# A change to a kernel

A Trainium2 kernel in raw Bass. Each change is traced through the code before it is run; then its result is given, and at the end why.

## The inputs

From the reference program:

~~~python
kernel_name = 'mk_adj_preln_d2_adj_r2_9c2e24'
_drawn_inputs = setup_inputs
def setup_inputs(seed: int=0):
    np.random.seed(seed)
    _w = jnp.asarray
    def _rec_inputs():
        import jax
        import jax.numpy as jnp
        _gk = jax.random.key(seed)
        x = -0.0005207 + 1.001 * jax.random.normal(jax.random.fold_in(_gk, 1), (4096, 128), jnp.float32)
        _w = (1.0 + jnp.arange(4096, dtype=jnp.float32)) ** (-0.5)
        _w = _w / _w.mean()
        _pij = jnp.clip(0.00390625 * _w[:, None] * _w[None, :], 0.0, 1.0)
        _a = jax.random.uniform(jax.random.fold_in(_gk, 2), (4096, 4096)) < _pij
        _a = jnp.logical_or(_a, jnp.eye(4096, dtype=bool))
        _af = _a.astype(jnp.float32)
        _af = _af * jax.random.uniform(jax.random.fold_in(_gk, 3), (4096, 4096), jnp.float32, 0.05, 1)
        adj = _af
        return (x, adj)
    x, adj = _rec_inputs()
    def _L0_gnn_setup():
        import jax, jax.numpy as jnp
        import numpy as np
        N = 4096
        D_IN = 128
        D_OUT = 128
        key = jax.random.key(seed)
        k1, k2, k3 = jax.random.split(key, 3)
        input = jax.random.normal(k1, (N, D_IN), dtype=jnp.float32)
        adjacencyMatrix = jax.random.uniform(k2, (N, N), dtype=jnp.float32)
        W = jax.random.normal(k3, (D_OUT, D_IN), dtype=jnp.float32) * (1.0 / np.sqrt(D_IN))
        return {'input': input, 'adjacencyMatrix': adjacencyMatrix, 'W': W}
    _L0_gnn_all = _L0_gnn_setup()
    _L0_gnn_in = {k: v for k, v in _L0_gnn_all.items() if k in ('W',)}
    del _L0_gnn_all
    def _L1_gnn_setup():
        import jax, jax.numpy as jnp
        import numpy as np
        N = 10000
        D = 128
        F = 128
        K = F // 8
        key = jax.random.key(seed)
        k1, k2, k3, k4, k5 = jax.random.split(key, 5)
        h = jax.random.normal(k1, (N, D), dtype=jnp.float32)
        adj = jax.random.uniform(k2, (N, N), dtype=jnp.float32)
        W1 = jax.random.normal(k3, (D, K), dtype=jnp.float32) * 0.05
        W2 = jax.random.normal(k4, (K, D, F), dtype=jnp.float32) * 0.05
        b = jax.random.normal(k5, (K, F), dtype=jnp.float32) * 0.05
        return {'h': h, 'adj': adj, 'W1': W1, 'W2': W2, 'b': b}
    _L1_gnn_all = _L1_gnn_setup()
    _L1_gnn_in = {k: v for k, v in _L1_gnn_all.items() if k in ('W1', 'W2', 'b')}
    del _L1_gnn_all
    return {'x': x, 'adj': adj, 'L0_gnn_W': _L0_gnn_in['W'], 'L1_gnn_W1': _L1_gnn_in['W1'], 'L1_gnn_W2': _L1_gnn_in['W2'], 'L1_gnn_b': _L1_gnn_in['b']}
def setup_inputs(seed=0):
    import zlib
    import numpy as np
    out = dict(_drawn_inputs(seed))
    spreads = {}
    factors = {}
    for name, (base, spread) in spreads.items():
        noise = np.random.default_rng([zlib.crc32(name.encode()), seed]).standard_normal(out[name].shape)
        drawn = base * np.exp(spread * noise) if base else spread * noise
        out[name] = jnp.asarray(drawn.astype(out[name].dtype))
    for name, factor in factors.items():
        out[name] = (out[name] * factor).astype(out[name].dtype)
    return out
~~~

## The kernel

This version passes the check below. Parts that the changes do not touch are left out, as marked.

~~~python
from contextlib import ExitStack
import concourse.bass as bass
from concourse import mybir
P = 128
ALU = mybir.AluOpType
ACT = mybir.ActivationFunctionType
F32 = mybir.dt.float32
F32R = mybir.dt.float32r
class Steps:
    def __init__(self, sem, base=0):
        self.sem, self.base, self.n = sem, base, 0
    def inc(self, instruction):
        instruction.then_inc(self.sem, 1)
        self.n += 1
    def wait(self, eng):
        eng.wait_ge(self.sem, self.base + self.n)
def two_graph_layers(nc, x_in, adj, adj_t, w_t, w1, w2, b, out):
    N, F = x_in.shape
    K = w1.shape[1]
    T = N // P
# ... lines 21 to 32 stand in the diff
            return ctx.enter_context(nc.sbuf_tensor(name, shape, dtype))
        def sem(name):
            return ctx.enter_context(nc.semaphore(name))
# ... lines 36 to 44 stand in the diff
        w1_raw = sb("w1_raw", [P, K])
        bs = sb("bs", [K, F])
        ident = sb("ident", [P, P])
        ones = sb("ones", [P, 2])
        eps = sb("eps", [P, 1])
        zero = sb("zero", [P, 1])
        stats = sb("stats", [P, T, 6])
        tmp = sb("tmp", [P, 5, T])
        ln = sb("ln", [P, T, 2])
        natsum = sb("natsum", [P, T])
        rows = sb("rows", [P, T])
        root = sb("root", [P, T])
        dnew = sb("dnew", [P, 2])
        deg = sb("deg", [P, T])
        coef = sb("coef", [P, 2, 2])
# ... lines 60 to 101 stand in the diff
        s_part = sem("part_block_ready")
        s_strip_read = sem("strip_read_by_vector")
        s_tail = sem("tail_product_ready")
        s_tail_added = sem("tail_added")
        s_rowps = sem("rowsum_in_psum")
        s_rows = sem("rowsum_ready")
        s_root = sem("root_ready")
# ... lines 109 to 114 stand in the diff
        s_evac = sem("propagated_out_of_psum_by_scalar")
        s_evacv = sem("propagated_out_of_psum_by_vector")
        s_pg = sem("propagated_group_copied")
        s_y = sem("y_ready")
        s_x1 = sem("x1_ready")
        s_passed = sem("scalar_wait_passed")
        s_var2 = sem("variance2_ready")
        s_std2 = sem("std2_ready")
        s_ln2 = sem("ln2_ready")
        s_h2 = sem("h2_ready")
        s_tr = sem("h2_transposed")
        s_h2t = sem("h2t_copied")
        s_nodeps = sem("node_in_psum")
        s_node = sem("node_copied")
        s_node_t = sem("node_t_copied")
        s_prod = sem("mix_products_ready")
        s_bank = [sem(f"mix_bank_read{q}") for q in range(Q)]
        s_pool = sem("pool_steps")
        s_sum = sem("tile_sums_read")
        s_mixed = sem("mixed_ready")
        s_w_split = sem("weights_hi_ready")
        s_w_lo = sem("weights_lo_ready")
        s_h2t_lo = sem("h2t_lo_ready")
        s_hi = sem("unit_hi_ready")
        s_lo = sem("unit_lo_ready")
        s_pass = sem("pool_wait_passed")
        s_um = sem("unit_multiplied")
        s_relu = sem("chunk_activated")
        s_back = sem("chunk_transposed_back")
        s_res = sem("chunk_result_ready")
        s_out = sem("result_stored")
        block = ctx.enter_context(nc.Block())
# ... lines 147 to 170 stand in the diff
            sp.wait_ge(s_step, T)
            sp.wait_ge(s_strip_read, T)
            for u in range(NU):
                load_unit(0, u)
            with sp.Fori(1, NC) as c:
                for u in range(NU):
                    sp.wait_ge(s_lo, c * NU + (u + 1 - NU))
                    load_unit(c, u)
            sp.wait_ge(s_out, 16 * NC)
        @block.gpsimd
        def _(pool):
            nc.gpsimd.memset(eps[:, :], EPS).then_inc(s_const, 1)
            nc.gpsimd.memset(zero[:, :], 0.0).then_inc(s_const, 1)
            nc.gpsimd.memset(w1_hi[:, K:P].bitcast(F32), 0.0).then_inc(s_const, 1)
            nc.gpsimd.memset(w1_lo[:, K:P].bitcast(F32), 0.0).then_inc(s_const, 1)
            nc.gpsimd.memset(ones[:, :], 1.0).then_inc(s_const, 1)
            nc.gpsimd.memset(ident[:, :], 0.0).then_inc(s_const, 1)
            pool.wait_ge(s_const, 6)
            nc.gpsimd.affine_select(out=ident[:, :], in_=ident[:, :], compare_op=ALU.not_equal, fill=1.0, base=0,
                                    pattern=[[-1, P]], channel_multiplier=1).then_inc(s_const, 1)
            def merge(g, t, step):
                idx = g * G + t
                p, a = prods[:, t, :], accs[:, t, :]
                pool.wait_ge(s_bank[Q - 1], idx + 1)
                if len(scalar_banks(t)) > 1:
                    pool.wait_ge(s_bank[1], idx + 1)
                    step.inc(nc.gpsimd.tensor_tensor(a, a, p[:, CH:2 * CH], ALU.add))
                    step.wait(pool)
                step.inc(nc.gpsimd.tensor_tensor(a[:, 0:2 * F], a[:, 0:2 * F], a[:, 2 * F:4 * F], ALU.add))
                step.wait(pool)
                step.inc(nc.gpsimd.tensor_tensor(a[:, 0:F], a[:, 0:F], a[:, F:2 * F], ALU.add))
                pool.wait_ge(step.sem, step.base + step.n)
                pool.sem_inc(s_pass, 1)
                dst = bass.ds(g * CH + t * P, P)
                step.inc(nc.gpsimd.tensor_copy(mixed_hi[:, dst], a[:, 0:F]))
                pool.wait_ge(step.sem, step.base + step.n)
                pool.sem_inc(s_pass, 1)
                nc.gpsimd.tensor_tensor(mixed_lo[:, dst], a[:, 0:F], mixed_hi[:, dst].bitcast(F32),
                                        ALU.subtract).then_inc(s_mixed, 1)
            with pool.Fori(0, NC) as g:
                per = sum(2 + len(scalar_banks(t)) for t in range(G))
                step = Steps(s_pool, g * per)
                for t in range(G):
                    merge(g, t, step)
                assert step.n == per
        @block.scalar
        def _(act):
# ... lines 218 to 232 stand in the diff
                nc.scalar.activation(root[:, k:k + 1], rows[:, k:k + 1], ACT.Sqrt,
                                     bias=zero[:, 0:1]).then_inc(s_root, 1)
                act.wait_ge(s_coef, k + 1)
                if k >= 2:
# ... lines 237 to 261 stand in the diff
                nc.scalar.activation(tmp[:, 0, 0:G], tmp[:, 4, 0:G], ACT.Sqrt, bias=zero[:, 0:1]).then_inc(s_std2, 1)
            def normed(g, first=False):
                if not first:
                    act.wait_ge(s_tr, g)
                pass_wait(s_ln2, g + 1)
                for t in range(G):
                    nc.scalar.activation(tile(h2, t), at(xs, g * CH + t * P, P), ACT.Relu, scale=ln2[:, t, 0:1],
                                         bias=ln2[:, t, 1:2]).then_inc(s_h2, 1)
            def high_part(g, par, slot_used=True):
                act.wait_ge(s_tr, g + 1)
                if slot_used:
                    act.wait_ge(s_prod, (g - 1) * (Q * G))
                nc.scalar.activation(h2_hi[:, par, :], ps_t[:, :], ACT.Copy).then_inc(s_h2t, 1)
            def copy_node_t(g):
                pass_wait(s_nodeps, g + 1)
                nc.scalar.activation(node_t[:, bass.ds(g * CH, CH)], ps_node_t[0:K, :], ACT.Copy).then_inc(s_node_t, 1)
            def products(g, par, t, first=False):
                idx = g * G + t
                if not first:
                    act.wait_ge(s_mixed, idx - G + 1)
                act.wait_ge(s_node, g + 1)
                for q in scalar_banks(t):
                    act.wait_ge(s_prod, g * (Q * G) + (t * Q + q + 1))
                    for kk in range(KQ):
                        k = q * KQ + kk
                        ins = nc.scalar.activation(prods[:, t, k * F:(k + 1) * F], mix_bank(q, t)[:, kk * F:(kk + 1) * F],
                                                   ACT.Copy, scale=node[:, par, t * K + k:t * K + k + 1])
                    ins.then_inc(s_bank[q], 1)
            def group(g, par, first=False, more=2, slot_used=True):
                if more > 1:
                    copy_group(g + 2)
                products(g, par, 0, first)
                if more > 0:
                    normed(g + 1)
                products(g, par, 1, first)
                if more > 0:
                    high_part(g + 1, 1 - par, slot_used)
                products(g, par, 2, first)
                if more > 1:
                    std(g + 2)
# ... lines 302 to 314 stand in the diff
                group(it * 2, 0)
                group(it * 2 + 1, 1)
            group(NC - 2, 0, more=1)
            group(NC - 1, 1, more=0)
            act.wait_ge(s_prod, Q * T)
            def activate(c, h):
                act.wait_ge(s_um, c * NU + NU)
                nc.scalar.activation(act2[:, h, :], ps[h][:, :], ACT.Relu).then_inc(s_relu, 1)
            def store(c):
                act.wait_ge(s_res, c + 1)
                act.dma_start(out.rearrange("(t p) f -> p t f", p=P)[:, bass.ds(c * G, G), :],
                              at(xs, c * CH, CH).rearrange("p (t f) -> p t f", f=F)).then_inc(s_out, 16)
            def chunk(c, h, first=False):
                for u in range(NU):
                    if not (first and u < 2):
                        act.wait_ge(s_um, c * NU + (u - 1))
                    act.wait_ge(s_unit[u], c * 16 + 16)
                    nc.scalar.activation(adj_hi[:, u % 2, :], unit[u], ACT.Copy).then_inc(s_hi, 1)
# ... lines 333 to 338 left out
            with act.Fori(1, NC // 2) as it:
                chunk(it * 2, 0)
                chunk(it * 2 + 1, 1)
            activate(NC - 1, 1)
            store(NC - 1)
        @block.vector
        def _(dve):
            v = Steps(s_v)
            def then(instruction, step):
                step.inc(instruction)
                step.wait(dve)
            def variance(st, n, step):
                total, gap, sq, var = tmp[:, 1, 0:n], tmp[:, 2, 0:n], tmp[:, 3, 0:n], tmp[:, 4, 0:n]
                step.inc(nc.vector.tensor_tensor(total, st[:, 0:n, 1], st[:, 0:n, 4], ALU.add))
                step.inc(nc.vector.tensor_tensor(gap, st[:, 0:n, 1], st[:, 0:n, 4], ALU.subtract))
                then(nc.vector.tensor_tensor(sq, st[:, 0:n, 2], st[:, 0:n, 5], ALU.add), step)
                then(nc.vector.tensor_scalar(sq, sq, 1.0 / F, EPS, ALU.mult, ALU.add), step)
                then(nc.vector.tensor_tensor(gap, gap, gap, ALU.mult), step)
                return nc.vector.scalar_tensor_tensor(out=var, in0=gap, scalar=0.25, in1=sq, op0=ALU.mult, op1=ALU.add)
            def inverse_root(square, rt, dst, s, step):
                then(nc.vector.reciprocal(dst, rt), step)
                then(nc.vector.tensor_tensor(s, dst, dst, ALU.mult), step)
                then(nc.vector.tensor_tensor(s, s, square, ALU.mult), step)
                then(nc.vector.tensor_scalar(s, s, -0.5, 1.5, ALU.mult, ALU.add), step)
                then(nc.vector.tensor_tensor(dst, dst, s, ALU.mult), step)
            def ln_scales(n, dst, step):
                rstd = tmp[:, 0, 0:n]
                inverse_root(tmp[:, 4, 0:n], tmp[:, 0, 0:n], tmp[:, 2, 0:n], tmp[:, 3, 0:n], step)
                rstd = tmp[:, 2, 0:n]
# ... lines 368 to 408 stand in the diff
                        v.inc(nc.vector.tensor_copy(part[:, rest], strip[:, rest]))
                    else:
# ... lines 411 to 434 stand in the diff
                    xt = at(xs, g * CH + t * P, P)
                    step.inc(nc.vector.scalar_tensor_tensor(out=xt, in0=tile(ps_y, t), scalar=at(deg, g * G + t, 1),
                                                            in1=xt, op0=ALU.mult, op1=ALU.add))
                step.wait(dve)
                dve.sem_inc(s_x1, 1)
            def prep_var(g, step):
                for t in range(G):
                    step.inc(nc.vector.bn_stats(stats[:, t, :], at(xs, g * CH + t * P, P)))
                step.wait(dve)
                variance(stats, G, step).then_inc(s_var2, 1)
            def prep_ln(g, step):
                dve.wait_ge(s_std2, g + 1)
                then(ln_scales(G, ln2, step), step)
                dve.sem_inc(s_ln2, 1)
            def prep_lo(g, par):
                dve.wait_ge(s_h2t, g + 1)
                nc.vector.tensor_tensor(h2_lo[:, par, :], ps_t[:, :], h2_hi[:, par, :].bitcast(F32),
                                        ALU.subtract).then_inc(s_h2t_lo, 1)
            def copy_node(g, par):
                dve.wait_ge(s_nodeps, g + 1)
                nc.vector.tensor_copy(node[:, par, :], ps_node[:, 0:G * K]).then_inc(s_node, 1)
            def combine(g, par, t, step, first=False):
                idx = g * G + t
                if not first:
                    dve.wait_ge(s_mixed, idx - G + 1)
# ... lines 460 to 462 left out
                for q in mine:
                    dve.wait_ge(s_prod, g * (Q * G) + (t * Q + q + 1))
                    for kk in range(KQ):
                        k = q * KQ + kk
                        acc = accs[:, t, kk * F:(kk + 1) * F]
                        before = acc
                        if q == mine[0]:
                            before = prods[:, t, kk * F:(kk + 1) * F]
                        elif kk < KQ - 1:
                            dve.wait_ge(step.sem, step.base + (step.n - KQ + 2))
                        else:
                            dve.wait_ge(s_bank[q - 1], idx + 1)
                        ins = nc.vector.scalar_tensor_tensor(out=acc, in0=mix_bank(q, t)[:, kk * F:(kk + 1) * F],
                                                             scalar=node[:, par, t * K + k:t * K + k + 1],
                                                             in1=before, op0=ALU.mult, op1=ALU.add)
                        if kk < KQ - 1:
                            step.inc(ins)
                        else:
                            ins.then_inc(s_bank[q], 1)
            def group(g, par, step, first=False, more=2):
                combine(g, par, 0, step, first)
                combine(g, par, 1, step, first)
                if more > 1:
                    prep_x1(g + 2, step)
                if more > 0:
                    prep_lo(g + 1, 1 - par)
                if more > 1:
                    prep_var(g + 2, step)
                combine(g, par, 2, step, first)
                if more > 0:
                    copy_node(g + 1, 1 - par)
                if more > 1:
                    prep_ln(g + 2, step)
# ... lines 496 to 501 stand in the diff
            prep_lo(0, 0)
            prep_ln(1, v)
            copy_node(0, 0)
            group(0, 0, v, first=True)
            per = 2 * ((KQ - 1) * sum(Q - len(scalar_banks(t)) for t in range(G)) + PREP)
            group(1, 1, v)
            base = v.n - per
            with dve.Fori(1, NC // 2 - 1) as it:
                step = Steps(s_v, it * per + base)
                group(it * 2, 0, step)
                group(it * 2 + 1, 1, step)
                assert step.n == per, (step.n, per)
            step = Steps(s_v, base + per * (NC // 2 - 1))
            group(NC - 2, 0, step, more=1)
            group(NC - 1, 1, step, more=0)
            dve.wait_ge(s_mixed, T)
            dve.wait_ge(s_prod, Q * T)
            def add_back(c, h):
                dve.wait_ge(s_back, c + 1)
                nc.vector.tensor_tensor(at(xs, c * CH, CH), ps[2 + h][:, :], at(xs, c * CH, CH),
                                        ALU.add).then_inc(s_res, 1)
            def chunk(c, h, first=False):
                for u in range(NU):
                    dve.wait_ge(s_hi, c * NU + (u + 1))
                    nc.vector.tensor_tensor(adj_lo[:, u % 2, :], unit[u], adj_hi[:, u % 2, :].bitcast(F32),
                                            ALU.subtract).then_inc(s_lo, 1)
                    if u == 3 and not first:
                        add_back(c - 1, 1 - h)
            chunk(0, 0, first=True)
            chunk(1, 1)
            with dve.Fori(1, NC // 2) as it:
                chunk(it * 2, 0)
                chunk(it * 2 + 1, 1)
            add_back(NC - 1, 1)
# ... lines 536 to 565 stand in the diff
                    if node_used:
                        pe.wait_ge(s_node, g - 1)
                pe.wait_ge(s_pg, g + 1)
# ... lines 569 to 574 stand in the diff
                pe.wait_ge(s_h2, (g + 1) * G)
                for t in range(G):
                    ins = nc.tensor.transpose(tile(ps_t, t), tile(h2, t), ident[:, :])
                ins.then_inc(s_tr, 1)
            def three(dst, left, right, first=True, last=True):
                (lh, ll), (rh, rl) = left, right
                nc.tensor.matmul(dst, lh, rh, start=first, stop=False)
                nc.tensor.matmul(dst, lh, rl, start=False, stop=False)
                return nc.tensor.matmul(dst, ll, rh, start=False, stop=last)
            def nodes(g, par, more=True):
                if more:
                    pe.wait_ge(s_x1, g + 2)
                pe.wait_ge(s_h2t_lo, g + 1)
                h = (h2_hi[:, par, :], h2_lo[:, par, :])
                for t in range(G):
                    three(ps_node[:, t * K:(t + 1) * K], [tile(x, t) for x in h], (w1_hi[:, 0:K], w1_lo[:, 0:K]))
# ... lines 591 to 596 stand in the diff
                    cols = slice(q * CH, (q + 1) * CH)
                    three(mix_bank(q, t)[:, :], (tile(h2_hi[:, par, :], t), tile(h2_lo[:, par, :], t)),
                          (w2_hi[:, cols], w2_lo[:, cols])).then_inc(s_prod, 1)
            def group(g, par, first=False, more=2):
                mix_products(g, par, 0, first)
                if more > 1:
                    y_product(g + 2)
                mix_products(g, par, 1, first)
                if more > 0:
                    transposes(g + 1)
                mix_products(g, par, 2)
# ... lines 608 to 614 stand in the diff
            group(0, 0, first=True)
            group(1, 1)
            with pe.Fori(1, NC // 2 - 1) as it:
                group(it * 2, 0)
                group(it * 2 + 1, 1)
            group(NC - 2, 0, more=1)
            group(NC - 1, 1, more=0)
            pe.wait_ge(s_mixed, T)
            pe.wait_ge(s_node_t, NC)
            def back(c, h, bank_used=True):
                if bank_used:
                    pe.wait_ge(s_res, c - 1)
                pe.wait_ge(s_relu, c + 1)
                for t in range(G):
                    ins = nc.tensor.transpose(tile(ps[2 + h], t), tile(act2[:, h, :], t), ident[:, :])
                ins.then_inc(s_back, 1)
            def chunk(c, h, first=False, bank_used=True):
                nc.tensor.matmul(ps[h][:, :], bs[:, :], node_t[:, bass.ds(c * CH, CH)], start=True, stop=False)
                for u in range(NU):
                    mixed = [(tile(mixed_hi, u * UJ + j), tile(mixed_lo, u * UJ + j)) for j in range(UJ)]
                    pe.wait_ge(s_hi, c * NU + (u + 1))
                    for j in range(UJ):
                        for m in mixed[j]:
                            nc.tensor.matmul(ps[h][:, :], m, adj_hi[:, u % 2, j * CH:(j + 1) * CH],
                                             start=False, stop=False)
                    pe.wait_ge(s_lo, c * NU + (u + 1))
                    for j in range(UJ):
                        ins = nc.tensor.matmul(ps[h][:, :], mixed[j][0], adj_lo[:, u % 2, j * CH:(j + 1) * CH],
                                               start=False, stop=(u == NU - 1 and j == UJ - 1))
                    ins.then_inc(s_um, 1)
# ... lines 645 to 650 left out
            with pe.Fori(2, NC // 2) as it:
                chunk(it * 2, 0)
                chunk(it * 2 + 1, 1)
            back(NC - 1, 1)
PREP = 4 + 4 + 5 + 5 + 2
def kernel(x, adj, L0_gnn_W, L1_gnn_W1, L1_gnn_W2, L1_gnn_b):
# ... lines 657 to 659 left out
    adj = np.asarray(adj)
    arrays = {
        "x": np.ascontiguousarray(x),
        "adj": np.ascontiguousarray(adj),
        "adj_t": np.ascontiguousarray(adj.T),
        "w_t": np.ascontiguousarray(np.asarray(L0_gnn_W).T),
        "w1": np.ascontiguousarray(L1_gnn_W1),
        "w2": np.ascontiguousarray(L1_gnn_W2),
# ... lines 668 to 675 left out
~~~

## The check

Each version is built for the chip and then run in the instruction-level simulator with its race detector on. The run must end, and the outputs must be finite and agree with the reference within bounds. A version can fail by a data race, a semaphore race, a deadlock, NaN or inf, wrong values, a read of memory that it has not written, or a refusal by the build. The simulator fills memory that was never written with NaN and refuses most reads of bytes that still belong to an earlier tile.

## Change 1, to the kernel above

~~~diff
--- before.py
+++ after.py
@@ -21,12 +21,15 @@
     CH = 512
     NC = N // CH
     G = CH // P
-    R = 4
+    R = 8
+    RS = 4
+    W = 6
     KQ = CH // F
     Q = K // KQ
     UJ = 4
     NU = T // UJ
     EPS = 1e-5
+    X_LOTS = [(0, 4), (4, 16), (16, T)]
     assert F == P and NC == 8 and NU == 8 and T % R == 0
     with ExitStack() as ctx:
         def sb(name, shape, dtype=F32):
@@ -36,9 +39,8 @@
         def alloc(stack, name, shape, dtype=F32):
             return stack.enter_context(nc.sbuf_tensor(name, shape, dtype))
         xs = sb("xs", [P, N])
-        prop_t = sb("prop_t", [P, N])
-        node_t = prop_t[0:K, :]
-        w2_raw = prop_t[:, 0:K * F]
+        tail_sum = sb("tail_sum", [P, CH])
+        near = sb("near", [P, 2, P])
         part_blk = sb("part_blk", [P, 2, P])
         feat = sb("feat", [P, 2, F])
         w_ts = sb("w_ts", [P, F])
@@ -60,42 +62,48 @@
         ln2 = sb("ln2", [P, G, 2])
         node = sb("node", [P, 2, G * K])
         act2 = sb("act2", [P, 2, CH])
+        w1_hi = sb("w1_hi", [P, P], F32R)
+        w1_lo = sb("w1_lo", [P, P], F32R)
+        far_w = (T - W) * P
+        with ExitStack() as early:
+            far = alloc(early, "far", [P, 2, far_w])
+            ring = alloc(early, "ring", [P, R, N])
+            part = alloc(early, "part", [P, N])
         with ExitStack() as early:
             w2_hi = alloc(early, "w2_hi", [P, K * F], F32R)
             w2_lo = alloc(early, "w2_lo", [P, K * F], F32R)
-            w1_hi = alloc(early, "w1_hi", [P, P], F32R)
-            w1_lo = alloc(early, "w1_lo", [P, P], F32R)
+            prods = alloc(early, "prods", [P, G, 2 * KQ * F])
             prop_g = alloc(early, "prop_g", [P, CH])
             h2 = alloc(early, "h2", [P, CH])
             h2_hi = alloc(early, "h2_hi", [P, 2, CH], F32R)
             h2_lo = alloc(early, "h2_lo", [P, 2, CH], F32R)
-            prods = alloc(early, "prods", [P, G, 2 * KQ * F])
+        w2_raw = prods[:, 0:2, :].rearrange("p t n -> p (t n)")
         adj_hi = sb("adj_hi", [P, 2, UJ * CH], F32R)
         adj_lo = sb("adj_lo", [P, 2, UJ * CH], F32R)
-        stage_2 = 2 * K * F + 2 * P + 6 * CH + 2 * G * KQ * F
+        stage_2 = 2 * K * F + 6 * CH + 2 * G * KQ * F
         sb("rest_of_stage_2_buffers", [P, stage_2 - 4 * UJ * CH])
-        with ExitStack() as early:
-            pieces = alloc(early, "pieces", [P, (R + 2) * N])
-            part = alloc(early, "part", [P, N])
-        ring = [pieces[:, s * N:(s + 1) * N] for s in range(R)]
-        nat = [pieces[:, (R + s) * N:(R + s + 1) * N] for s in range(2)]
+        prop_t = sb("prop_t", [P, N])
+        node_t = prop_t[0:K, :]
         units = sb("units", [P, NU * UJ * CH])
         unit = [units[:, s * UJ * CH:(s + 1) * UJ * CH] for s in range(NU)]
         accs = sb("accs", [P, G, KQ * F])
         mixed_hi = sb("mixed_hi", [P, N], F32R)
         mixed_lo = sb("mixed_lo", [P, N], F32R)
+        assert 3 * K * F <= 2 * far_w
         ps = [ctx.enter_context(nc.psum_tensor(f"ps{i}", [P, CH], F32)) for i in range(8)]
         tail, psrow = ps[7], ps[7][:, 0:1]
+        total = [ps[NC - 2 - c] for c in range(NC - 1)]
         ps_y, ps_node = ps[6], ps[6]
         ps_t, ps_node_t = ps[7], ps[7]
         def mix_bank(q, t):
             return ps[q + 2 * (t % 2)] if q >= 2 else ps[q]
         def scalar_banks(t):
             return [0] if t == 0 else [0, 1]
-        s_x = sem("x_landed")
+        s_x = [sem(f"x_landed{i}") for i in range(len(X_LOTS))]
         s_w = sem("weights_landed")
-        s_nat = [sem(f"nat_landed{i}") for i in range(2)]
-        s_ring = [sem(f"strip_landed{i}") for i in range(R)]
+        s_far = [sem(f"far_landed{i}") for i in range(2)]
+        s_near = [sem(f"near_landed{i}") for i in range(2)]
+        s_ring = [sem(f"strip_landed{i}") for i in range(RS)]
         s_unit = [sem(f"unit_landed{i}") for i in range(NU)]
         s_const = sem("constants_set")
         s_natsum = sem("natural_part_summed")
@@ -109,6 +117,7 @@
         s_coef = sem("coefficients_ready")
         s_feat = sem("features_ready")
         s_step = sem("step_multiplied")
+        s_done = sem("chunk_complete")
         s_v = sem("vector_steps")
         s_var = sem("variance_ready")
         s_std = sem("std_ready")
@@ -147,24 +156,47 @@
         adj_u = adj_t.rearrange("(u j p) i -> u p j i", j=UJ, p=P)
         def tile(buf, t):
             return buf[:, t * P:(t + 1) * P]
+        def near_of(k):
+            return min(W, T - k)
+        def near_loads(k):
+            first = min(near_of(k), R - k % R)
+            return [(k, first)] + ([(k + first, near_of(k) - first)] if first < near_of(k) else [])
+        def strip_loads(k):
+            left = [(0, k - W + 1)] if k >= W else []
+            return left + ([(k + 1, T)] if k + 1 < T else [])
+        def landed(loads, k, every):
+            return 16 * sum(len(loads(i)) for i in range(k % every, k + 1, every))
         def at(buf, start, size):
             return buf[:, bass.ds(start, size)]
         @block.sync
         def _(sp):
             def load_rows(k):
-                if k >= 2:
-                    sp.wait_ge(s_natsum, k - 1)
-                sp.dma_start(nat[k % 2][:, 0:N - k * P], adj[k * P:(k + 1) * P, k * P:N]).then_inc(s_nat[k % 2], 16)
+                if k + W - 1 >= R:
+                    sp.wait_ge(s_step, k + W - R)
+                    sp.wait_ge(s_strip_read, k + W - R)
+                for first, n in near_loads(k):
+                    sp.dma_start(ring[:, first % R:first % R + n, k * P:(k + 1) * P],
+                                 adj_t[first * P:(first + n) * P, k * P:(k + 1) * P].rearrange(
+                                     "(d p) i -> p d i", p=P)).then_inc(s_near[k % 2], 16)
+                if k + W < T:
+                    if k >= 2:
+                        sp.wait_ge(s_natsum, k - 1)
+                    sp.dma_start(far[:, k % 2, 0:N - (k + W) * P],
+                                 adj[k * P:(k + 1) * P, (k + W) * P:N]).then_inc(s_far[k % 2], 16)
+            def load_x(lot):
+                a, b = X_LOTS[lot]
+                sp.dma_start(xs[:, a * F:b * F].rearrange("p (t f) -> p t f", f=F),
+                             x_in[a * P:b * P, :].rearrange("(t p) f -> p t f", p=P)).then_inc(s_x[lot], 16)
             load_rows(0)
-            sp.dma_start(xs[:, :].rearrange("p (t f) -> p t f", f=F),
-                         x_in.rearrange("(t p) f -> p t f", p=P)).then_inc(s_x, 16)
+            load_x(0)
             for k in range(T):
-                if k >= R:
-                    sp.wait_ge(s_step, k - R + 1)
-                    sp.wait_ge(s_strip_read, k - R + 1)
-                sp.dma_start(ring[k % R], adj_t[k * P:(k + 1) * P, :]).then_inc(s_ring[k % R], 16)
+                for a, b in strip_loads(k):
+                    sp.dma_start(ring[:, k % R, a * P:b * P],
+                                 adj_t[k * P:(k + 1) * P, a * P:b * P]).then_inc(s_ring[k % RS], 16)
                 if k + 1 < T:
                     load_rows(k + 1)
+                if k + 1 < len(X_LOTS):
+                    load_x(k + 1)
             def load_unit(c, u):
                 sp.dma_start(unit[u].rearrange("p (j i) -> p j i", j=UJ),
                              adj_u[u][:, :, bass.ds(c * CH, CH)]).then_inc(s_unit[u], 16)
@@ -218,15 +250,17 @@
             act.dma_start(w_ts[:, :], w_t).then_inc(s_w, 16)
             act.dma_start(w1_raw[:, :], w1).then_inc(s_w, 16)
             act.dma_start(bs[:, :], b).then_inc(s_w, 16)
-            act.dma_start(w2_raw.rearrange("c (k f) -> c k f", f=F), w2.rearrange("k c f -> c k f")).then_inc(s_w, 16)
             act.wait_ge(s_const, 7)
             def sum_rows(k):
-                n = N - k * P
-                act.wait_ge(s_nat[k % 2], 16 * (k // 2 + 1))
-                nc.scalar.activation(nat[k % 2][:, 0:n], nat[k % 2][:, 0:n], ACT.Copy,
+                n = N - (k + W) * P
+                act.wait_ge(s_far[k % 2], 16 * (k // 2 + 1))
+                nc.scalar.activation(far[:, k % 2, 0:n], far[:, k % 2, 0:n], ACT.Copy,
                                      accum_out=natsum[:, k:k + 1]).then_inc(s_natsum, 1)
-            act.wait_ge(s_var, 1)
-            nc.scalar.activation(tmp[:, 0, :], tmp[:, 4, :], ACT.Sqrt, bias=zero[:, 0:1]).then_inc(s_std, 1)
+            def std_x(lot):
+                n = X_LOTS[lot][1] - X_LOTS[lot][0]
+                act.wait_ge(s_var, lot + 1)
+                nc.scalar.activation(tmp[:, 0, 0:n], tmp[:, 4, 0:n], ACT.Sqrt, bias=zero[:, 0:1]).then_inc(s_std, 1)
+            std_x(0)
             sum_rows(0)
             for k in range(T):
                 act.wait_ge(s_rows, k + 1)
@@ -237,25 +271,28 @@
                     act.wait_ge(s_step, k - 1)
                 nc.scalar.activation(feat[:, k % 2, :], tile(xs, k), ACT.Relu, scale=coef[:, k % 2, 0:1],
                                      bias=coef[:, k % 2, 1:2]).then_inc(s_feat, 1)
-                if k + 1 < T:
+                if k + 1 < len(X_LOTS):
+                    std_x(k + 1)
+                if k + 1 + W < T:
                     sum_rows(k + 1)
-                if k == T // 2:
+                if k == T - W:
+                    act.wait_ge(s_natsum, T - W)
+                    act.dma_start(w2_raw.rearrange("c (k f) -> c k f", f=F),
+                                  w2.rearrange("k c f -> c k f")).then_inc(s_w, 16)
+                if k == T - W + 2:
                     act.wait_ge(s_w, 64)
                     nc.scalar.activation(w2_hi[:, :], w2_raw, ACT.Copy).then_inc(s_w_split, 1)
                     nc.scalar.activation(w1_hi[:, 0:K], w1_raw[:, :], ACT.Copy).then_inc(s_w_split, 1)
-            act.wait_ge(s_w_lo, 2)
-            act.wait_ge(s_step, T)
-            for c in range(0, NC - 1, 2):
-                nc.scalar.activation(prop_t[:, c * CH:(c + 1) * CH], ps[c][:, :], ACT.Copy).then_inc(s_evac, 1)
-            act.wait_ge(s_evac, 4)
-            act.wait_ge(s_evacv, 3)
-            act.wait_ge(s_tail_added, T)
+            act.wait_ge(s_done, 1)
+            nc.scalar.activation(prop_g[:, :], total[0][:, :], ACT.Copy).then_inc(s_pg, 1)
+            def leave_psum(c):
+                act.wait_ge(s_done, c + 1)
+                nc.scalar.activation(prop_t[:, c * CH:(c + 1) * CH], total[c][:, :], ACT.Copy).then_inc(s_evac, 1)
             def pass_wait(semaphore, value):
                 act.wait_ge(semaphore, value)
                 act.sem_inc(s_passed, 1)
-            def copy_group(g, first=False):
-                if not first:
-                    pass_wait(s_y, g)
+            def copy_group(g):
+                pass_wait(s_y, g)
                 nc.scalar.activation(prop_g[:, :], at(prop_t, g * CH, CH), ACT.Copy).then_inc(s_pg, 1)
             def std(g):
                 act.wait_ge(s_var2, g + 1)
@@ -302,13 +339,18 @@
                 products(g, par, 3, first)
                 if more > 0:
                     copy_node_t(g + 1)
-            copy_group(0, first=True)
+            leave_psum(2)
+            leave_psum(4)
             std(0)
             normed(0, first=True)
+            act.wait_ge(s_evacv, 1)
             copy_group(1)
+            leave_psum(6)
             high_part(0, 0, slot_used=False)
             std(1)
             copy_node_t(0)
+            act.wait_ge(s_evac, 3)
+            act.wait_ge(s_evacv, 4)
             group(0, 0, first=True, slot_used=False)
             group(1, 1)
             with act.Fori(1, NC // 2 - 1) as it:
@@ -368,41 +410,59 @@
                 step.inc(nc.vector.tensor_copy(dst[:, 0:n, 0], rstd))
                 return nc.vector.scalar_tensor_tensor(out=dst[:, 0:n, 1], in0=tmp[:, 1, 0:n], scalar=-0.5, in1=rstd,
                                                       op0=ALU.mult, op1=ALU.mult)
-            dve.wait_ge(s_x, 16)
-            for t in range(T):
-                v.inc(nc.vector.bn_stats(stats[:, t, :], tile(xs, t)))
-            v.wait(dve)
-            variance(stats, T, v).then_inc(s_var, 1)
-            dve.wait_ge(s_std, 1)
-            then(ln_scales(T, ln, v), v)
+            def norm_x(lot):
+                a, b = X_LOTS[lot]
+                dve.wait_ge(s_x[lot], 16)
+                for t in range(a, b):
+                    v.inc(nc.vector.bn_stats(stats[:, t, :], tile(xs, t)))
+                v.wait(dve)
+                variance(stats[:, a:b, :], b - a, v).then_inc(s_var, 1)
+                dve.wait_ge(s_std, lot + 1)
+                then(ln_scales(b - a, ln[:, a:b, :], v), v)
+            def near_sum(k):
+                def block(d):
+                    return ring[:, (k + d) % R, k * P:(k + 1) * P]
+                dve.wait_ge(s_near[k % 2], landed(near_loads, k, 2))
+                terms = [block(d) for d in range(near_of(k))]
+                if k >= 1:
+                    terms.append(ring[:, (k - 1) % R, k * P:(k + 1) * P])
+                if k >= 2:
+                    terms.append(tile(part, k))
+                if k >= 2:
+                    dve.wait_ge(s_rowps, k - 1)
+                two, rest = [near[:, 0, :], near[:, 1, :]], terms[4:]
+                last = part_blk[:, k % 2, :]
+                if len(terms) == 3:
+                    then(nc.vector.tensor_tensor(two[0], terms[0], terms[1], ALU.add), v)
+                    return nc.vector.tensor_tensor(last, two[0], terms[2], ALU.add)
+                for i in range(2):
+                    v.inc(nc.vector.tensor_tensor(two[i], terms[2 * i], terms[2 * i + 1], ALU.add))
+                for n, term in enumerate(rest):
+                    dve.wait_ge(v.sem, v.n - 1)
+                    v.inc(nc.vector.tensor_tensor(two[n % 2], two[n % 2], term, ALU.add))
+                v.wait(dve)
+                return nc.vector.tensor_tensor(last, two[0], two[1], ALU.add)
             def degree(k):
-                dve.wait_ge(s_natsum, k + 1)
-                if k == 0:
-                    nc.vector.tensor_copy(rows[:, 0:1], natsum[:, 0:1]).then_inc(s_rows, 1)
+                dve.wait_ge(s_rowps, k + 1)
+                if k + W < T:
+                    dve.wait_ge(s_natsum, k + 1)
+                    nc.vector.tensor_tensor(rows[:, k:k + 1], psrow, natsum[:, k:k + 1], ALU.add).then_inc(s_rows, 1)
                 else:
-                    dve.wait_ge(s_rowps, k)
-                    nc.vector.tensor_tensor(rows[:, k:k + 1], psrow, natsum[:, k:k + 1], ALU.add).then_inc(s_rows, 1)
+                    nc.vector.tensor_copy(rows[:, k:k + 1], psrow).then_inc(s_rows, 1)
                 dve.wait_ge(s_root, k + 1)
                 inverse_root(rows[:, k:k + 1], root[:, k:k + 1], deg[:, k:k + 1], dnew[:, 0:1], v)
                 if k >= 2:
                     dve.wait_ge(s_feat, k - 1)
                 nc.vector.tensor_scalar(coef[:, k % 2, :], ln[:, k, :], deg[:, k:k + 1], None,
                                         ALU.mult).then_inc(s_coef, 1)
+            near_sum(0).then_inc(s_part, 1)
+            norm_x(0)
             degree(0)
-            tail_sum = prop_t[:, N - CH:N]
             for k in range(T):
-                strip = ring[k % R]
-                dve.wait_ge(s_ring[k % R], 16 * (k // R + 1))
+                strip = ring[:, k % R, :]
+                dve.wait_ge(s_ring[k % RS], landed(strip_loads, k, RS))
                 if k + 1 < T:
-                    if k == 0:
-                        ins = nc.vector.tensor_copy(part_blk[:, 1, :], tile(strip, 1))
-                    else:
-                        v.wait(dve)
-                        if k >= 2:
-                            dve.wait_ge(s_rowps, k - 1)
-                        ins = nc.vector.tensor_tensor(part_blk[:, (k + 1) % 2, :], tile(part, k + 1),
-                                                      tile(strip, k + 1), ALU.add)
-                    ins.then_inc(s_part, 1)
+                    near_sum(k + 1).then_inc(s_part, 1)
                 if k + 2 < T:
                     rest = slice((k + 2) * P, N)
                     if k == 0:
@@ -411,24 +471,29 @@
                         v.inc(nc.vector.tensor_tensor(part[:, rest], part[:, rest], strip[:, rest], ALU.add))
                 dve.wait_ge(s_tail, k + 1)
                 if k == 0:
-                    nc.vector.tensor_copy(tail_sum, tail[:, :]).then_inc(s_tail_added, 1)
+                    nc.vector.tensor_copy(tail_sum[:, :], tail[:, :]).then_inc(s_tail_added, 1)
                 else:
                     dve.wait_ge(s_tail_added, k)
-                    nc.vector.tensor_tensor(tail_sum, tail_sum, tail[:, :], ALU.add).then_inc(s_tail_added, 1)
+                    nc.vector.tensor_tensor(tail_sum[:, :], tail_sum[:, :], tail[:, :], ALU.add)\
+                        .then_inc(s_tail_added, 1)
                 v.wait(dve)
-                dve.wait_ge(s_part, min(k + 1, T - 1))
+                dve.wait_ge(s_part, min(k + 2, T))
                 dve.sem_inc(s_strip_read, 1)
                 if k + 1 < T:
                     degree(k + 1)
-                if k == T // 2 + 1:
+                if k + 1 < len(X_LOTS):
+                    norm_x(k + 1)
+                if k == T - 2:
                     dve.wait_ge(s_w_split, 2)
                     nc.vector.tensor_tensor(w2_lo[:, :], w2_raw, w2_hi[:, :].bitcast(F32),
                                             ALU.subtract).then_inc(s_w_lo, 1)
                     nc.vector.tensor_tensor(w1_lo[:, 0:K], w1_raw[:, :], w1_hi[:, 0:K].bitcast(F32),
                                             ALU.subtract).then_inc(s_w_lo, 1)
-            dve.wait_ge(s_step, T)
-            for c in range(1, NC - 1, 2):
-                nc.vector.tensor_copy(prop_t[:, c * CH:(c + 1) * CH], ps[c][:, :]).then_inc(s_evacv, 1)
+            def leave_psum(c):
+                dve.wait_ge(s_done, c + 1)
+                nc.vector.tensor_copy(prop_t[:, c * CH:(c + 1) * CH], total[c][:, :]).then_inc(s_evacv, 1)
+            dve.wait_ge(s_w_lo, 2)
+            leave_psum(1)
             def prep_x1(g, step):
                 dve.wait_ge(s_y, g + 1)
                 for t in range(G):
@@ -496,6 +561,10 @@
                 combine(g, par, 3, step, first)
             prep_x1(0, v)
             prep_var(0, v)
+            leave_psum(3)
+            leave_psum(5)
+            dve.wait_ge(s_tail_added, T)
+            nc.vector.tensor_copy(prop_t[:, N - CH:N], tail_sum[:, :]).then_inc(s_evacv, 1)
             prep_ln(0, v)
             prep_x1(1, v)
             prep_var(1, v)
@@ -536,30 +605,10 @@
         @block.tensor
         def _(pe):
             pe.wait_ge(s_const, 7)
-            def step1(k, j, first=False, last=False):
-                f = feat[:, j % 2, :]
-                strip = ring[j]
-                pe.wait_ge(s_feat, k + 1)
-                nc.tensor.matmul(tail[:, :], f, strip[:, N - CH:N], start=True, stop=True).then_inc(s_tail, 1)
-                for c in range(NC - 1):
-                    if c == 3 and not last:
-                        pe.wait_ge(s_part, k + 1)
-                        pe.wait_ge(s_tail_added, k + 1)
-                        nc.tensor.matmul(psrow, part_blk[:, (j + 1) % 2, :], ones[:, 0:1], start=True,
-                                         stop=True).then_inc(s_rowps, 1)
-                    ins = nc.tensor.matmul(ps[c][:, :], f, strip[:, c * CH:(c + 1) * CH], start=first, stop=last)
-                ins.then_inc(s_step, 1)
-            for k in range(R):
-                pe.wait_ge(s_ring[k], 16)
-                step1(k, k, first=(k == 0))
-            with pe.Fori(1, T // R - 1) as it:
-                for j in range(R):
-                    pe.wait_ge(s_ring[j], it * 16 + 16)
-                    step1(it * R + j, j)
-            for j in range(R):
-                pe.wait_ge(s_ring[j], 16 * (T // R))
-                step1(T - R + j, j, last=(j == R - 1))
-            pe.wait_ge(s_w, 64)
+            def row_sum(k, slot):
+                pe.wait_ge(s_part, k + 1)
+                nc.tensor.matmul(psrow, part_blk[:, slot, :], ones[:, 0:1], start=True, stop=True)\
+                    .then_inc(s_rowps, 1)
             def y_product(g, first=False, node_used=True):
                 if not first:
                     pe.wait_ge(s_x1, g)
@@ -569,6 +618,37 @@
                 for t in range(G):
                     ins = nc.tensor.matmul(tile(ps_y, t), tile(prop_g, t), w_ts[:, :], start=True, stop=True)
                 ins.then_inc(s_y, 1)
+            def step1(k, j, slot, first=False, last=False):
+                f = feat[:, j % 2, :]
+                pe.wait_ge(s_feat, k + 1)
+                nc.tensor.matmul(tail[:, :], f, slot(NC - 1), start=True, stop=True).then_inc(s_tail, 1)
+                for c in range(NC - 1):
+                    if c == 3 and not last:
+                        pe.wait_ge(s_tail_added, k + 1)
+                        row_sum(k + 1, (j + 1) % 2)
+                    ins = nc.tensor.matmul(total[c][:, :], f, slot(c), start=first, stop=last)
+                    if last:
+                        if c < NC - 2:
+                            ins.then_inc(s_done, 1)
+                        if c == 3:
+                            y_product(0, first=True)
+                ins.then_inc(s_step, 1)
+            def strip_of(k):
+                return lambda c: ring[:, k % R, c * CH:(c + 1) * CH]
+            ring_flat = ring[:, :, :].rearrange("p r n -> p (r n)")
+            row_sum(0, 0)
+            for k in range(RS):
+                pe.wait_ge(s_ring[k], landed(strip_loads, k, RS))
+                step1(k, k, strip_of(k), first=(k == 0))
+            with pe.Fori(1, T // RS - 1) as it:
+                half = pe.snap((it & 1) * (RS * N))
+                for j in range(RS):
+                    pe.wait_ge(s_ring[j], it * 32 + (landed(strip_loads, RS + j, RS) - 32))
+                    step1(it * RS + j, j, lambda c: ring_flat[:, bass.ds(half + (j * N + c * CH), CH)])
+            for k in range(T - RS, T):
+                pe.wait_ge(s_ring[k % RS], landed(strip_loads, k, RS))
+                step1(k, k % RS, strip_of(k), last=(k == T - 1))
+            pe.wait_ge(s_w_lo, 2)
             def transposes(g, first=False):
                 if not first:
                     pe.wait_ge(s_node_t, g)
@@ -591,6 +671,9 @@
                 three(ps_node_t[:, :], (w1_hi[:, :], w1_lo[:, :]), h).then_inc(s_nodeps, 1)
             def mix_products(g, par, t, first=False):
                 for q in range(Q):
+                    if first and t == 0 and q == 0:
+                        pe.wait_ge(s_evac, 3)
+                        pe.wait_ge(s_evacv, 4)
                     back = 1 if q < 2 else 2
                     if not (first and t < back):
                         pe.wait_ge(s_bank[q], g * G + (t + 1 - back))
@@ -608,7 +691,6 @@
                 if more > 0:
                     nodes(g + 1, 1 - par, more > 1)
                 mix_products(g, par, 3)
-            y_product(0, first=True)
             y_product(1, node_used=False)
             transposes(0, first=True)
             nodes(0, 0)
~~~

### Trace

**Step 1. Hunks in order.**
- Constants: `R` becomes 8, `RS = 4`, `W = 6`, `X_LOTS` has three lots.
- Buffers: `tail_sum` and `near` are added, and `w1_hi`/`w1_lo` move out of the overlay. `far`, `ring` and `part` overlay the stage 2 and 3 buffers, `w2_raw` moves into `prods`, and `prop_t` moves into the overlay.
- Semaphores: `s_x` per lot, `s_far`, `s_near`, `s_ring` of four, `s_done`.
- Sync: near blocks, far rows, split strips, x in lots.
- Scalar: `std_x` per lot, `sum_rows` on `far`, a later w2 load, PSUM evacuation by `s_done`.
- Vector: `norm_x` per lot, `near_sum`, a changed `degree`, evacuation.
- Tensor: `row_sum`, `step1` with banks `total[c]`, a loop with `half`, an early `y_product(0)`.

**Step 2. Space.** The overlay's first layout is 2·3328 + 8·4096 + 4096 = 43520 floats. The second layout is 11264 + 4096 + 16384 + 2048 + 8192 = 41984. The persistent buffers add up to about 7746 floats. The sum is 51266 floats, or 205064 bytes per partition. The Trainium skill's SBUF page gives about 208 KiB usable (212992 bytes), so about 7.7 KiB remain. `3 * K * F` = 6144 ≤ 6656, so the assert holds.

**Step 3. Does the row sum cover each column once?** For row block k, `far` holds columns from k+6 on, and the near blocks are strips k..k+5. Strip k-1 is added directly, and `part` holds strips 0..k-2, because strip j adds only tiles from j+2 on. `strip_loads(j)` leaves out tiles j-5..j, which are the ones the near loads put in slot j. The term counts are 6 at k=0, 7 at k=1, 4 at k=30 and 3 at k=31. The three-term branch handles the last one. Coverage is exact.

**Step 4. Ring thresholds.** Strips 0..5 have one load, 6..30 two, and 31 one. At j=0, it=1 the tensor loop waits for 32 (strips 0 and 4); at it=2 for 64. At j=2, it=1 it waits for 48, and at it=2 for 80, which matches strips 2, 6, 10. `half` at it=1 selects slots 4..7 for k=4..7, and at it=6 slots 0..3 for k=24..27. The last four steps are static. These counts agree.

**Step 5. Are two near loads in flight on one semaphore?** `load_rows(2)` tests `k + W - 1 >= R`, which is 7 ≥ 8 and false, so its near load is issued with no wait; the `s_natsum` wait comes after it. It raises `s_near[0]`, as `load_rows(0)` does. Vector waits for `s_near[0]` ≥ 16 in `near_sum(0)`. The DMA page of the Trainium skill warns that two DMAs in flight on one semaphore can fill such a wait before the first has landed. From k=3 on, `s_strip_read >= k - 2` puts the load after `near_sum(k-2)`. The hole is therefore only at k=2, and it is a real hazard of class C.

**Step 6. Start of the stage, by engine.** Vector runs `near_sum(0)` (`s_part`=1), then `norm_x(0)`, whose `variance(...).then_inc(s_var, 1)` gives `s_var`=1, and waits for `s_std` 1. Scalar's `std_x(0)` supplies it, then `sum_rows(0)` makes `s_natsum`=1. Tensor's `row_sum(0)` makes `s_rowps`=1. Vector's `degree(0)` passes its `s_rowps` and `s_natsum` waits and raises `s_rows` to 1. Scalar enters k=0, raises `s_root` to 1, and vector raises `s_coef` to 1. Scalar writes the feature and raises `s_feat` to 1. Tensor runs the tail product of step 0, so `s_tail`=1. Everything moves up to here.

**Step 7. First trip, k=0, scalar.** After the feature the order is `if k + 1 < len(X_LOTS): std_x(k + 1)`, and only then `if k + 1 + W < T: sum_rows(k + 1)`. `std_x(1)` begins with `act.wait_ge(s_var, lot + 1)`, which is `s_var` ≥ 2. Who raises it? Only the variance of `norm_x(1)`.

**Step 8. First trip, k=0, vector.** It runs `near_sum(1)`, copies the strip into `part`, waits for `s_tail` 1, copies the tail, and raises `s_strip_read`. Then comes `degree(k + 1)` and after it `norm_x(k + 1)`. `degree(1)` waits for `s_rowps` ≥ 2, which tensor can supply at c == 3 after `s_tail_added` 1 and `s_part` 2. Since 1 + 6 < 32, it also executes `dve.wait_ge(s_natsum, k + 1)`, which is `s_natsum` ≥ 2.

The second increment of `s_natsum` belongs to `sum_rows(1)`. On scalar that call follows `std_x(1)`, which is stuck on `s_var` ≥ 2. `norm_x(1)` would raise `s_var`, but it follows `degree(1)` on vector. The cycle is closed:
- scalar waits for vector's `norm_x(1)`;
- vector waits for scalar's `sum_rows(1)`.

A second edge confirms it. `degree(1)` also waits for `s_root` ≥ 2, whose activation stands in scalar's trip k=1, again behind `std_x(1)`.

**Step 9. Can anything break the cycle?** `s_var` gets one increment per lot in the printed lines, and `s_natsum` one per `sum_rows`. Waits on one engine's stream cannot be passed by later instructions of that stream, and the cycle depends on no DMA timing. Lot 0 covers tiles 0..3, so no earlier call normalises lot 1. Tensor finishes step 0 and then waits for `s_feat` ≥ 2, which never comes. Sync stops within a few strips, at the `s_step` and `s_natsum` waits.

**Step 10. Remaining places, briefly.** The late w2 load goes into `far` bytes after `s_natsum` 26, which is ordered. `prop_g` lies in slot 0 and is written after `s_done` 1, when strip 24 has long been read. The support for `it & 1` inside `snap` is not shown by the printed lines.

**Step 11. Weighing.** Two faults stand. The shared `s_near[0]` count at k=2 is a possible semaphore race that a detector might report early. The scalar-vector cycle in the first trip is certain on every schedule, and nothing after step 0 can complete. The forecast is a hang, with a semaphore race as the second possibility.

Verdict before the run: it deadlocks (chance of passing: 3 in 100).

### Result

The version failed with a semaphore race.

~~~text
SemaphoreRace: SP (I-60) increments semaphore 106:near_landed0 from 16 to 32 and is not ordered after DVE (I-1405)'s wait for it >= 16, which can be met by SP (I-52) (incremented it to 16) and also by this update: on hardware the wait may pass after either.
~~~

## Trying a fix

Step 5 found it. `near_landed0` is `s_near[0]`. The SP update from 16 to 32 is the near load of `load_rows(2)`, unordered after the DVE wait for 16 in `near_sum(0)`. The load needs `s_part` at 1, which that sum raises; later loads already have `s_strip_read`.

~~~diff
--- before.py
+++ after.py
@@ -175,4 +175,6 @@
                     sp.wait_ge(s_step, k + W - R)
                     sp.wait_ge(s_strip_read, k + W - R)
+                elif k >= 2:
+                    sp.wait_ge(s_part, k - 1)
                 for first, n in near_loads(k):
                     sp.dma_start(ring[:, first % R:first % R + n, k * P:(k + 1) * P],
@@ -272,6 +274,6 @@
                 nc.scalar.activation(feat[:, k % 2, :], tile(xs, k), ACT.Relu, scale=coef[:, k % 2, 0:1],
                                      bias=coef[:, k % 2, 1:2]).then_inc(s_feat, 1)
-                if k + 1 < len(X_LOTS):
-                    std_x(k + 1)
+                if 0 < k < len(X_LOTS):
+                    std_x(k)
                 if k + 1 + W < T:
                     sum_rows(k + 1)
@@ -287,5 +289,8 @@
             nc.scalar.activation(prop_g[:, :], total[0][:, :], ACT.Copy).then_inc(s_pg, 1)
             def leave_psum(c):
-                act.wait_ge(s_done, c + 1)
+                if c < NC - 2:
+                    act.wait_ge(s_done, c + 1)
+                else:
+                    act.wait_ge(s_step, T)
                 nc.scalar.activation(prop_t[:, c * CH:(c + 1) * CH], total[c][:, :], ACT.Copy).then_inc(s_evac, 1)
             def pass_wait(semaphore, value):
~~~

The `s_part` wait orders the third near load. Two hidden hangs are closed too: `std_x(k)` now follows the root and feature of trip k, breaking the cycle of steps 7 and 8, and `leave_psum(6)` waited for `s_done` 7 although only six increments exist, so it takes `s_step` at T. The recounted ring and overlay orders hold. The risk is a further overlap or count later in the overlay that the early stop concealed. Chance of passing: 76 in 100.

The patched version passed the check.

The pass confirms the three hunks together; none was run alone, and the patched version was not run on a chip. The `s_part` wait cures the race without extra order: the `elif` acts only at k=2. It gives up issuing that near load before `near_sum(0)` is done. The hunks for `std_x(k)` and `leave_psum(6)` mend hangs that follow from the code but that no run reached. No further place shows the same slip.

## Why change 1 failed

An increment that can also meet a wait must be ordered after that wait, if the wait did not count it, or after the increments that the wait counted; otherwise it is a semaphore race. Before the change the row load stood behind `sp.wait_ge(s_natsum, k - 1)` from k=2 on. The change issues the near load ahead of that wait.

A result on a chip could be wrong: the Trainium skill's DMA page says early engine completions of a second DMA can fill the count before the first has landed, and reports stale partitions measured on trn2. No run on a chip is shown.

The trace in hindsight. Step 5 found the race, but step 11 ranked it wrongly, as "a possible semaphore race that a detector might report early". The checker asks only for an order, so the race needs no unlucky timing. Step 9 says sync stops "within a few strips" without asking which increment precedes that stop. In sync's trip k=1, `load_rows(2)` issues its near load before its first wait, so the hang cannot prevent the increment. Step 9 is also wrong to name the `s_step` wait as a stop: step 0 completes, so `load_rows(3)` passes `s_step` >= 1 and sync stops at its `s_natsum` >= 2.

The cycle of steps 7 to 9 follows from the code, but it is not what the message reports.

Step 10 missed another hang: `leave_psum(6)` waits for `s_done` >= 7, while `if c < NC - 2:` gives only six increments, c=0 to 5.

To carry over. When loads share a semaphore, check from the first reuse on that each increment is ordered after the wait that did not count it, or after the increments which that wait counted. A guard gives this order only if it is already active at that reuse and stands before the DMA. A deadlock elsewhere does not hide an unordered increment that needs nothing from the stalled engines, if the wait that it can meet also comes before its engine stalls.
